# A change to a kernel

A Trainium2 kernel in raw Bass. Each change is traced through the code before it is run; then its result is given, and at the end why.

## The inputs

From the reference program:

~~~python
kernel_name = 'mk_dlrm_tower_d1_rec_r8_18a944'
~~~

The reference program's inputs, by name, type and shape:

~~~text
dense_ctx: float32 [512, 16]
ids: int32 [512, 32]
tbl_0: float32 [1250, 64]
tbl_1: float32 [12500, 64]
tbl_2: float32 [1250, 64]
tbl_3: float32 [1250, 64]
tbl_4: float32 [1000, 64]
tbl_5: float32 [1250, 64]
tbl_6: float32 [12500, 64]
tbl_7: float32 [1000, 64]
tbl_8: float32 [1000, 64]
tbl_9: float32 [12500, 64]
tbl_10: float32 [12500, 64]
tbl_11: float32 [125000, 64]
tbl_12: float32 [125000, 64]
tbl_13: float32 [125000, 64]
tbl_14: float32 [12500, 64]
tbl_15: float32 [1250, 64]
tbl_16: float32 [1000, 64]
tbl_17: float32 [1250, 64]
tbl_18: float32 [1250, 64]
tbl_19: float32 [1250, 64]
tbl_20: float32 [12500, 64]
tbl_21: float32 [12500, 64]
tbl_22: float32 [1250, 64]
tbl_23: float32 [1250, 64]
tbl_24: float32 [1250, 64]
tbl_25: float32 [1000, 64]
tbl_26: float32 [1250, 64]
tbl_27: float32 [1250, 64]
tbl_28: float32 [1250, 64]
tbl_29: float32 [1000, 64]
tbl_30: float32 [1250, 64]
tbl_31: float32 [1000, 64]
W_top1: float32 [512, 512]
b_top1: float32 [512]
W_top2: float32 [512, 256]
b_top2: float32 [256]
W_top3: float32 [256, 1]
L0_rec_kernel: float32 [64, 496, 64]
~~~

## The kernel

This version passes the check below.

~~~python
from contextlib import ExitStack
import numpy as np
import concourse.bass as bass
from concourse import mybir
from concourse.alu_op_type import AluOpType as ALU
F32, F32R, I32 = mybir.dt.float32, mybir.dt.float32r, mybir.dt.int32
ACT = mybir.ActivationFunctionType
P = 128
BATCH, FIELDS, EMBED = 512, 32, 64
DENSE, HID1, HID2 = 16, 512, 256
NB = BATCH // P
GROUPS = FIELDS // 2
PSUM_BANKS, BANK = 8, 512
BLOCKS = [(j, pair) for j in range(1, FIELDS) for pair in range((j + 1) // 2)]
NBLOCKS = len(BLOCKS)
UNIT = 2
UNITS = [(j, pair, min(UNIT, (j + 1) // 2 - pair)) for j in range(1, FIELDS)
         for pair in range(0, (j + 1) // 2, UNIT)]
NUNITS = len(UNITS)
FIRST_BLOCK = [sum(u[2] for u in UNITS[:k]) for k in range(NUNITS + 1)]
UNITS_THROUGH = [sum(u[0] <= j for u in UNITS) for j in range(FIELDS)]
CHUNK = 64
CHUNKS = NBLOCKS // CHUNK
STRIPS = 4
SEL_W = 62
K_GROUP = 16
K_GROUPS = NBLOCKS // K_GROUP
K_STAGES = 3
K_RING = 8
M_RING = 3
T_RING = 3
P_RING = 6
LAG = 2
EARLY = 10
def unit_of_block(t):
    return next(k for k in range(NUNITS) if FIRST_BLOCK[k + 1] > t)
OPERANDS_AFTER = {-1: [0, 1]}
for _f in range(2, FIELDS):
    _last = UNITS_THROUGH[_f - 1] - 1
    _first = UNITS_THROUGH[_f - 2]
    OPERANDS_AFTER.setdefault(_last if _f <= EARLY else (_first + _last) // 2, []).append(_f)
SPLIT_AFTER = {-1: [0, 1]}
for _g in range(2, K_GROUPS):
    _at = UNITS_THROUGH[_g - 1] - 1 if _g < K_RING else unit_of_block(K_GROUP * (_g - K_RING + 1) + 8)
    SPLIT_AFTER.setdefault(_at, []).append(_g)
def tower(nc, ids, tables, kernel_t, consts, w1, dense_t, b1, w2, b2, w3, y):
    ctx = ExitStack()
    with ctx:
        def sb(name, shape, dt=F32):
            return ctx.enter_context(nc.sbuf_tensor(name, shape, dt))
        def ps(name, shape):
            return ctx.enter_context(nc.psum_tensor(name, shape, F32))
        def sem(name):
            return ctx.enter_context(nc.semaphore(name))
        idx = sb("idx", [P, FIELDS * NB], I32)
        rows = sb("rows", [P, FIELDS, NB, EMBED])
        const = sb("const", [P, P + SEL_W])
        identity, selector = const[:, 0:P], const[:, P:P + SEL_W]
        rows_twice = sb("rows_twice", [P, 2, NB, 2, EMBED])
        e_pair = sb("e_pair", [P, GROUPS, BATCH])
        e_hi = sb("e_hi", [P, M_RING, BATCH], F32R)
        e_lo = sb("e_lo", [P, M_RING, BATCH], F32R)
        k_stage = sb("k_stage", [P, K_STAGES, K_GROUP // 2, P])
        k_split = sb("k_split", [P, K_RING * K_GROUP // 2, 2, P], F32R)
        prod = sb("prod", [P, P_RING, UNIT * BATCH])
        z_sb = sb("z_sb", [P, CHUNKS, BATCH])
        dense_sb = sb("dense_sb", [P, BATCH])
        w1_sb = sb("w1_sb", [P, CHUNKS + 1, HID1])
        w2_sb = sb("w2_sb", [P, HID1 // P, HID2])
        w3_sb = sb("w3_sb", [P, HID2 // P])
        b1_sb = sb("b1_sb", [P, HID1 // P])
        b2_sb = sb("b2_sb", [P, HID2 // P])
        h1_sb = rows[:, 0:8].rearrange("p (m f) t e -> p m (f t e)", m=4)
        h2_sb = rows[:, 8:12].rearrange("p (m f) t e -> p m (f t e)", m=2)
        y_sb = rows[0:1, 12:14].rearrange("p f t e -> p (f t e)")
        t_ps = ps("t_ps", [P, T_RING * UNIT, BANK])
        tr_ps = ps("tr_ps", [P, NB, P])
        z_ps = ps("z_ps", [P, BANK])
        ids_arrived = sem("ids_arrived")
        const_arrived = sem("const_arrived")
        weights_arrived = sem("weights_arrived")
        rows_arrived = [sem(f"rows_arrived_{f}") for f in range(FIELDS)]
        k_arrived = [sem(f"k_arrived_{s}") for s in range(K_STAGES)]
        k_hi_done = sem("k_hi_done")
        k_lo_done = sem("k_lo_done")
        doubled = sem("doubled")
        transposed = sem("transposed")
        e_hi_done = sem("e_hi_done")
        e_pair_done = sem("e_pair_done")
        e_lo_done = sem("e_lo_done")
        t_done = sem("t_done")
        prod_done = sem("prod_done")
        summed = sem("summed")
        z_done = sem("z_done")
        h1_ready, h1_act = sem("h1_ready"), sem("h1_act")
        h2_ready, h2_act = sem("h2_ready"), sem("h2_act")
        y_ready, y_done, y_stored = sem("y_ready"), sem("y_done"), sem("y_stored")
        block = ctx.enter_context(nc.Block())
        def halves(g):
            ring = (g % K_RING) * (K_GROUP // 2)
            at = slice(ring, ring + K_GROUP // 2)
            return g % K_STAGES, at, ((slice(0, 64), slice(64, 128), 0), (slice(64, 128), slice(0, 64), 1))
        def freed_units(g):
            return unit_of_block(K_GROUP * (g - K_RING + 1) - 1) + 1
        @block.sync
        def _(sp):
            sp.dma_start(idx[:], ids).then_inc(ids_arrived, 16)
            sp.dma_start(const[:], consts).then_inc(const_arrived, 16)
            for g in range(K_GROUPS):
                if g >= K_STAGES:
                    sp.wait_ge(k_lo_done, 2 * (g - K_STAGES + 1))
                n = K_GROUP // 2
                sp.dma_start(k_stage[:, g % K_STAGES], kernel_t[:, g * n:(g + 1) * n, :]).then_inc(
                    k_arrived[g % K_STAGES], 16)
                if g == K_STAGES:
                    for dst, src in ((w1_sb, w1), (w2_sb, w2), (w3_sb, w3), (b1_sb, b1), (b2_sb, b2),
                                     (dense_sb, dense_t)):
                        sp.dma_start(dst[:], src).then_inc(weights_arrived, 16)
            sp.wait_ge(y_done, 1)
            sp.dma_start(y, y_sb).then_inc(y_stored, 16)
            sp.wait_ge(y_stored, 16)
        @block.gpsimd
        def _(pool):
            pool.wait_ge(ids_arrived, 16)
            for f in range(FIELDS):
                for t in range(NB):
                    at = f * NB + t
                    nc.gpsimd.indirect_dma_start(
                        out=rows[:, f, t, :], out_offset=None, in_=tables[f],
                        in_offset=bass.IndirectOffsetOnAxis(ap=idx[:, at:at + 1], axis=0),
                    ).then_inc(rows_arrived[f], 16)
        @block.scalar
        def _(act):
            def operands(f):
                act.wait_ge(rows_arrived[f], 16 * NB)
                if f >= 2:
                    act.wait_ge(transposed, f - 1)
                nc.scalar.copy(rows_twice[:, f % 2],
                               rows[:, f].unsqueeze(2).broadcast_to([P, NB, 2, EMBED])).then_inc(doubled, 1)
                act.wait_ge(transposed, f + 1)
                half = slice(64 * (f % 2), 64 * (f % 2) + 64)
                nc.scalar.copy(e_pair[half, f // 2, :], tr_ps[half].rearrange("p t b -> p (t b)")).then_inc(
                    e_pair_done, 1)
                if f >= 1:
                    if f > M_RING:
                        act.wait_ge(t_done, UNITS_THROUGH[f - M_RING])
                    nc.scalar.copy(e_hi[:, f % M_RING, :], tr_ps[:].rearrange("p t b -> p (t b)")).then_inc(
                        e_hi_done, 1)
            def split(g):
                stage, at, parts = halves(g)
                act.wait_ge(k_arrived[stage], 16 * (g // K_STAGES + 1))
                if g >= K_RING:
                    act.wait_ge(t_done, freed_units(g))
                for here, _, col in parts:
                    nc.scalar.copy(k_split[here, at, col, :], k_stage[here, stage]).then_inc(k_hi_done, 1)
            for k in range(-1, NUNITS):
                for g in SPLIT_AFTER.get(k, ()):
                    split(g)
                for f in OPERANDS_AFTER.get(k, ()):
                    operands(f)
                done = FIRST_BLOCK[max(k - LAG, 0)] // CHUNK
                before = FIRST_BLOCK[max(k - 1 - LAG, 0)] // CHUNK
                for c in range(before, done):
                    act.wait_ge(summed, (c + 1) * CHUNK // STRIPS)
                    nc.scalar.copy(z_sb[:, c, :], z_ps[:]).then_inc(z_done, 1)
            act.wait_ge(summed, NBLOCKS // STRIPS)
            nc.scalar.copy(z_sb[:, CHUNKS - 1, :], z_ps[:]).then_inc(z_done, 1)
            act.wait_ge(weights_arrived, 16 * 6)
            for m in range(0, HID1 // P, 2):
                act.wait_ge(h1_ready, m + 1)
                nc.scalar.activation(h1_sb[:, m, :], t_ps[:, m, :], ACT.Relu, bias=b1_sb[:, m:m + 1]).then_inc(
                    h1_act, 1)
            act.wait_ge(h2_ready, 1)
            nc.scalar.activation(h2_sb[:, 0, :], t_ps[:, 4, :], ACT.Relu, bias=b2_sb[:, 0:1]).then_inc(h2_act, 1)
            act.wait_ge(y_ready, 1)
            nc.scalar.copy(y_sb, z_ps[0:1, :]).then_inc(y_done, 1)
        @block.vector
        def _(dve):
            def operands(f):
                if f >= 1:
                    dve.wait_ge(e_hi_done, f)
                    nc.vector.tensor_tensor(
                        e_lo[:, f % M_RING, :], tr_ps[:].rearrange("p t b -> p (t b)"),
                        e_hi[:, f % M_RING, :].bitcast(F32), ALU.subtract).then_inc(e_lo_done, 1)
            def split(g):
                stage, at, parts = halves(g)
                for n, (here, there, col) in enumerate(parts):
                    dve.wait_ge(k_hi_done, 2 * g + n + 1)
                    nc.vector.tensor_tensor(k_split[there, at, col, :], k_stage[here, stage],
                                            k_split[here, at, col, :].bitcast(F32),
                                            ALU.subtract).then_inc(k_lo_done, 1)
            for k in range(-1, NUNITS):
                if k >= 0:
                    j, pair, n = UNITS[k]
                    if pair + n == (j + 1) // 2 or pair == 0:
                        dve.wait_ge(e_pair_done, min(2 * (pair + n), j + 1))
                    if k >= P_RING:
                        dve.wait_ge(summed, -(-FIRST_BLOCK[k - P_RING + 1] // STRIPS))
                    dve.wait_ge(t_done, k + 1)
                    bank = UNIT * (k % T_RING)
                    nc.vector.tensor_tensor(
                        prod[:, k % P_RING, 0:n * BATCH], t_ps[:, bank:bank + n, :].rearrange("p n b -> p (n b)"),
                        e_pair[:, pair:pair + n, :].rearrange("p n b -> p (n b)"), ALU.mult).then_inc(prod_done, 1)
                for f in OPERANDS_AFTER.get(k, ()):
                    operands(f)
                for g in SPLIT_AFTER.get(k, ()):
                    split(g)
            dve.wait_ge(weights_arrived, 16 * 6)
            for m in range(1, HID1 // P, 2):
                dve.wait_ge(h1_ready, m + 1)
                nc.vector.tensor_scalar(h1_sb[:, m, :], t_ps[:, m, :], b1_sb[:, m:m + 1], 0.0, ALU.add,
                                        ALU.max).then_inc(h1_act, 1)
            dve.wait_ge(h2_ready, 2)
            nc.vector.tensor_scalar(h2_sb[:, 1, :], t_ps[:, 5, :], b2_sb[:, 1:2], 0.0, ALU.add,
                                    ALU.max).then_inc(h2_act, 1)
        @block.tensor
        def _(pe):
            def transpose(f):
                if f >= 1:
                    pe.wait_ge(e_pair_done, f)
                if f >= 2:
                    pe.wait_ge(e_lo_done, f - 1)
                pe.wait_ge(doubled, f + 1)
                for t in range(NB):
                    last = nc.tensor.transpose(tr_ps[:, t, :], rows_twice[:, f % 2, t].rearrange("p h e -> p (h e)"),
                                               identity)
                last.then_inc(transposed, 1)
            def sum_up(first):
                chunk, within = divmod(first, CHUNK)
                if chunk and not within:
                    pe.wait_ge(z_done, chunk)
                pe.wait_ge(prod_done, unit_of_block(first + STRIPS - 1) + 1)
                r = within // STRIPS
                for s in range(STRIPS):
                    k = unit_of_block(first + s)
                    col = (first + s - FIRST_BLOCK[k]) * BATCH
                    last = nc.tensor.matmul(
                        z_ps[32 * s:32 * s + 32, :], selector[:, SEL_W - 32 - 2 * r:SEL_W - 2 * r],
                        prod[:, k % P_RING, col:col + BATCH], start=(within == 0),
                        stop=(within == CHUNK - STRIPS))
                last.then_inc(summed, 1)
            pe.wait_ge(const_arrived, 16)
            sums = 0
            for k in range(-1, NUNITS):
                if k >= 0:
                    j, pair, n = UNITS[k]
                    if pair == 0:
                        pe.wait_ge(e_lo_done, j)
                    if k >= T_RING:
                        pe.wait_ge(prod_done, k - T_RING + 1)
                    for i in range(n):
                        t = FIRST_BLOCK[k] + i
                        if t % K_GROUP == 0:
                            pe.wait_ge(k_lo_done, 2 * (t // K_GROUP + 1))
                        tile = k_split[:, t // 2 % (K_RING * K_GROUP // 2), t % 2, :]
                        bank = t_ps[:, UNIT * (k % T_RING) + i, :]
                        nc.tensor.matmul(bank, tile, e_hi[:, j % M_RING, :], start=True, stop=False)
                        last = nc.tensor.matmul(bank, tile, e_lo[:, j % M_RING, :], start=False, stop=True)
                    last.then_inc(t_done, 1)
                for f in OPERANDS_AFTER.get(k, ()):
                    transpose(f)
                while sums + STRIPS <= FIRST_BLOCK[max(k - LAG + 1, 0)]:
                    sum_up(sums)
                    sums += STRIPS
            while sums < NBLOCKS:
                sum_up(sums)
                sums += STRIPS
            pe.wait_ge(weights_arrived, 16 * 6)
            pe.wait_ge(z_done, CHUNKS)
            for m in range(HID1 // P):
                cols = slice(m * P, (m + 1) * P)
                nc.tensor.matmul(t_ps[:, m, :], w1_sb[:, CHUNKS, cols], dense_sb[:], start=True, stop=False)
                for c in range(CHUNKS):
                    last = nc.tensor.matmul(t_ps[:, m, :], w1_sb[:, c, cols], z_sb[:, c, :], start=False,
                                            stop=(c == CHUNKS - 1))
                last.then_inc(h1_ready, 1)
            pe.wait_ge(h1_act, HID1 // P)
            for m in range(HID2 // P):
                for c in range(HID1 // P):
                    last = nc.tensor.matmul(t_ps[:, 4 + m, :], w2_sb[:, c, m * P:(m + 1) * P], h1_sb[:, c, :],
                                            start=(c == 0), stop=(c == HID1 // P - 1))
                last.then_inc(h2_ready, 1)
            pe.wait_ge(h2_act, HID2 // P)
            for c in range(HID2 // P):
                last = nc.tensor.matmul(z_ps[0:1, :], w3_sb[:, c:c + 1], h2_sb[:, c, :], start=(c == 0),
                                        stop=(c == HID2 // P - 1))
            last.then_inc(y_ready, 1)
def kernel(**inputs):
    import concourse.bacc as bacc
    from concourse.bass_utils import run_bass_kernel_spmd
    pair_index = {}
    for i in range(FIELDS):
        for j in range(i + 1, FIELDS):
            pair_index[i, j] = len(pair_index)
    ids = np.asarray(inputs["ids"]).reshape(NB, P, FIELDS).transpose(1, 2, 0).reshape(P, FIELDS * NB)
    k_in = np.asarray(inputs["L0_rec_kernel"])
    w1_in = np.asarray(inputs["W_top1"])
    k_t = np.zeros((P, NBLOCKS // 2, 2, EMBED), k_in.dtype)
    w1 = np.zeros((CHUNKS + 1, P, HID1), w1_in.dtype)
    for t, (j, pair) in enumerate(BLOCKS):
        for h in range(2):
            i = 2 * pair + h
            if i < j:
                n = pair_index[i, j]
                k_t[64 * (t % 2):64 * (t % 2) + 64, t // 2, h, :] = k_in[:, n, :]
                within = t % CHUNK
                w1[t // CHUNK, 32 * (within % STRIPS) + 2 * (within // STRIPS) + h] = w1_in[n]
    w1[CHUNKS, 0:DENSE] = w1_in[len(pair_index):]
    dense_in = np.asarray(inputs["dense_ctx"])
    dense_t = np.zeros((P, BATCH), dense_in.dtype)
    dense_t[0:DENSE] = dense_in.T
    consts = np.zeros((P, P + SEL_W), np.float32)
    consts[:, 0:P] = np.eye(P)
    consts[0:64, P + 30] = 1.0
    consts[64:128, P + 31] = 1.0
    arrays = {
        "ids": ids,
        **{f"table_{f}": np.asarray(inputs[f"tbl_{f}"]) for f in range(FIELDS)},
        "kernel_t": k_t.reshape(P, NBLOCKS // 2, 2 * EMBED),
        "consts": consts,
        "w1": w1.transpose(1, 0, 2),
        "dense_t": dense_t,
        "b1": np.asarray(inputs["b_top1"]).reshape(HID1 // P, P).T,
        "w2": np.asarray(inputs["W_top2"]).reshape(HID1 // P, P, HID2).transpose(1, 0, 2),
        "b2": np.asarray(inputs["b_top2"]).reshape(HID2 // P, P).T,
        "w3": np.asarray(inputs["W_top3"]).reshape(HID2 // P, P).T,
    }
    arrays = {n: np.ascontiguousarray(a) for n, a in arrays.items()}
    nc = bacc.Bacc("TRN2", target_bir_lowering=False, num_devices=1)
    ap = {n: nc.dram_tensor(n, a.shape, mybir.dt.from_np(a.dtype), kind="ExternalInput").ap()
          for n, a in arrays.items()}
    y = nc.dram_tensor("y", (1, BATCH), F32, kind="ExternalOutput").ap()
    tower(nc, ap["ids"], [ap[f"table_{f}"] for f in range(FIELDS)], ap["kernel_t"], ap["consts"], ap["w1"],
          ap["dense_t"], ap["b1"], ap["w2"], ap["b2"], ap["w3"], y)
    result = run_bass_kernel_spmd(nc, [arrays], core_ids=[0])
    return np.asarray(result.results[0]["y"]).reshape(BATCH, 1)
~~~

## The check

Each version is built for the chip and then run in the instruction-level simulator with its race detector on. The run must end, and the outputs must be finite and agree with the reference within bounds. A version can fail by a data race, a semaphore race, a deadlock, NaN or inf, wrong values, a read of memory that it has not written, or a refusal by the build. The simulator fills memory that was never written with NaN and refuses most reads of bytes that still belong to an earlier tile.

## Change 1, to the kernel above

~~~diff
--- before.py
+++ after.py
@@ -27,22 +27,35 @@
 K_GROUPS = NBLOCKS // K_GROUP
 K_STAGES = 3
 K_RING = 8
+ROW_RING = 16
 M_RING = 3
 T_RING = 3
-P_RING = 6
-LAG = 2
+COPY_RING = 2
+P_RING = 7
+LAG = 3
+POOL_SPLITS = 13
 EARLY = 10
 def unit_of_block(t):
     return next(k for k in range(NUNITS) if FIRST_BLOCK[k + 1] > t)
-OPERANDS_AFTER = {-1: [0, 1]}
+OPERANDS_AFTER, LO_AFTER = {-1: [0, 1]}, {-1: [0, 1]}
 for _f in range(2, FIELDS):
     _last = UNITS_THROUGH[_f - 1] - 1
-    _first = UNITS_THROUGH[_f - 2]
-    OPERANDS_AFTER.setdefault(_last if _f <= EARLY else (_first + _last) // 2, []).append(_f)
+    _middle = (UNITS_THROUGH[_f - 2] + _last) // 2
+    OPERANDS_AFTER.setdefault(_last if _f <= EARLY else _middle, []).append(_f)
+    LO_AFTER.setdefault(_last if _f <= EARLY else min(_middle + 2, _last), []).append(_f)
 SPLIT_AFTER = {-1: [0, 1]}
 for _g in range(2, K_GROUPS):
     _at = UNITS_THROUGH[_g - 1] - 1 if _g < K_RING else unit_of_block(K_GROUP * (_g - K_RING + 1) + 8)
     SPLIT_AFTER.setdefault(_at, []).append(_g)
+GATHERED = 24
+def on_pool(k):
+    return UNITS[k][0] >= GATHERED and k % 4 == 3
+def pool_units(k):
+    return sum(on_pool(i) for i in range(k + 1))
+def dve_units(k):
+    return k + 1 - pool_units(k)
+def split_on_pool(g):
+    return g >= POOL_SPLITS
 def tower(nc, ids, tables, kernel_t, consts, w1, dense_t, b1, w2, b2, w3, y):
     ctx = ExitStack()
     with ctx:
@@ -53,7 +66,7 @@
         def sem(name):
             return ctx.enter_context(nc.semaphore(name))
         idx = sb("idx", [P, FIELDS * NB], I32)
-        rows = sb("rows", [P, FIELDS, NB, EMBED])
+        rows = sb("rows", [P, ROW_RING, NB, EMBED])
         const = sb("const", [P, P + SEL_W])
         identity, selector = const[:, 0:P], const[:, P:P + SEL_W]
         rows_twice = sb("rows_twice", [P, 2, NB, 2, EMBED])
@@ -62,6 +75,7 @@
         e_lo = sb("e_lo", [P, M_RING, BATCH], F32R)
         k_stage = sb("k_stage", [P, K_STAGES, K_GROUP // 2, P])
         k_split = sb("k_split", [P, K_RING * K_GROUP // 2, 2, P], F32R)
+        t_copy = sb("t_copy", [P, COPY_RING, UNIT * BATCH])
         prod = sb("prod", [P, P_RING, UNIT * BATCH])
         z_sb = sb("z_sb", [P, CHUNKS, BATCH])
         dense_sb = sb("dense_sb", [P, BATCH])
@@ -83,13 +97,16 @@
         k_arrived = [sem(f"k_arrived_{s}") for s in range(K_STAGES)]
         k_hi_done = sem("k_hi_done")
         k_lo_done = sem("k_lo_done")
+        pool_lo_done = sem("pool_lo_done")
         doubled = sem("doubled")
         transposed = sem("transposed")
         e_hi_done = sem("e_hi_done")
         e_pair_done = sem("e_pair_done")
         e_lo_done = sem("e_lo_done")
         t_done = sem("t_done")
+        t_copied = sem("t_copied")
         prod_done = sem("prod_done")
+        pool_prod_done = sem("pool_prod_done")
         summed = sem("summed")
         z_done = sem("z_done")
         h1_ready, h1_act = sem("h1_ready"), sem("h1_act")
@@ -100,6 +117,20 @@
             ring = (g % K_RING) * (K_GROUP // 2)
             at = slice(ring, ring + K_GROUP // 2)
             return g % K_STAGES, at, ((slice(0, 64), slice(64, 128), 0), (slice(64, 128), slice(0, 64), 1))
+        def wait_for_lo(engine, g):
+            if split_on_pool(g):
+                engine.wait_ge(pool_lo_done, 2 * (g - POOL_SPLITS + 1))
+            else:
+                engine.wait_ge(k_lo_done, 2 * (g + 1))
+        def wait_for_sum(engine, k):
+            if k >= P_RING:
+                engine.wait_ge(summed, -(-FIRST_BLOCK[k - P_RING + 1] // STRIPS))
+        def split_lo(engine, g, done):
+            stage, at, parts = halves(g)
+            for n, (here, there, col) in enumerate(parts):
+                engine.wait_ge(k_hi_done, 2 * g + n + 1)
+                engine.tensor_tensor(k_split[there, at, col, :], k_stage[here, stage],
+                                     k_split[here, at, col, :].bitcast(F32), ALU.subtract).then_inc(done, 1)
         def freed_units(g):
             return unit_of_block(K_GROUP * (g - K_RING + 1) - 1) + 1
         @block.sync
@@ -108,7 +139,7 @@
             sp.dma_start(const[:], consts).then_inc(const_arrived, 16)
             for g in range(K_GROUPS):
                 if g >= K_STAGES:
-                    sp.wait_ge(k_lo_done, 2 * (g - K_STAGES + 1))
+                    wait_for_lo(sp, g - K_STAGES)
                 n = K_GROUP // 2
                 sp.dma_start(k_stage[:, g % K_STAGES], kernel_t[:, g * n:(g + 1) * n, :]).then_inc(
                     k_arrived[g % K_STAGES], 16)
@@ -123,20 +154,35 @@
         def _(pool):
             pool.wait_ge(ids_arrived, 16)
             for f in range(FIELDS):
+                if f >= ROW_RING:
+                    pool.wait_ge(doubled, f - ROW_RING + 1)
                 for t in range(NB):
                     at = f * NB + t
                     nc.gpsimd.indirect_dma_start(
-                        out=rows[:, f, t, :], out_offset=None, in_=tables[f],
+                        out=rows[:, f % ROW_RING, t, :], out_offset=None, in_=tables[f],
                         in_offset=bass.IndirectOffsetOnAxis(ap=idx[:, at:at + 1], axis=0),
                     ).then_inc(rows_arrived[f], 16)
+            for k in range(NUNITS):
+                for g in SPLIT_AFTER.get(k, ()):
+                    if split_on_pool(g):
+                        split_lo(nc.gpsimd, g, pool_lo_done)
+                if on_pool(k):
+                    j, pair, n = UNITS[k]
+                    pool.wait_ge(t_copied, pool_units(k))
+                    wait_for_sum(pool, k)
+                    nc.gpsimd.tensor_tensor(
+                        prod[:, k % P_RING, 0:n * BATCH], t_copy[:, pool_units(k) % COPY_RING, 0:n * BATCH],
+                        e_pair[:, pair:pair + n, :].rearrange("p n b -> p (n b)"), ALU.mult).then_inc(
+                            pool_prod_done, 1)
         @block.scalar
         def _(act):
-            def operands(f):
+            def double(f):
                 act.wait_ge(rows_arrived[f], 16 * NB)
                 if f >= 2:
                     act.wait_ge(transposed, f - 1)
                 nc.scalar.copy(rows_twice[:, f % 2],
-                               rows[:, f].unsqueeze(2).broadcast_to([P, NB, 2, EMBED])).then_inc(doubled, 1)
+                               rows[:, f % ROW_RING].unsqueeze(2).broadcast_to([P, NB, 2, EMBED])).then_inc(doubled, 1)
+            def operands(f):
                 act.wait_ge(transposed, f + 1)
                 half = slice(64 * (f % 2), 64 * (f % 2) + 64)
                 nc.scalar.copy(e_pair[half, f // 2, :], tr_ps[half].rearrange("p t b -> p (t b)")).then_inc(
@@ -146,6 +192,8 @@
                         act.wait_ge(t_done, UNITS_THROUGH[f - M_RING])
                     nc.scalar.copy(e_hi[:, f % M_RING, :], tr_ps[:].rearrange("p t b -> p (t b)")).then_inc(
                         e_hi_done, 1)
+                if f + 1 < FIELDS:
+                    double(f + 1)
             def split(g):
                 stage, at, parts = halves(g)
                 act.wait_ge(k_arrived[stage], 16 * (g // K_STAGES + 1))
@@ -153,7 +201,16 @@
                     act.wait_ge(t_done, freed_units(g))
                 for here, _, col in parts:
                     nc.scalar.copy(k_split[here, at, col, :], k_stage[here, stage]).then_inc(k_hi_done, 1)
+            double(0)
             for k in range(-1, NUNITS):
+                if k >= 0 and on_pool(k):
+                    n = UNITS[k][2]
+                    bank = UNIT * (k % T_RING)
+                    act.wait_ge(t_done, k + 1)
+                    if pool_units(k) > COPY_RING:
+                        act.wait_ge(pool_prod_done, pool_units(k) - COPY_RING)
+                    nc.scalar.copy(t_copy[:, pool_units(k) % COPY_RING, 0:n * BATCH],
+                                   t_ps[:, bank:bank + n, :].rearrange("p n b -> p (n b)")).then_inc(t_copied, 1)
                 for g in SPLIT_AFTER.get(k, ()):
                     split(g)
                 for f in OPERANDS_AFTER.get(k, ()):
@@ -182,29 +239,22 @@
                     nc.vector.tensor_tensor(
                         e_lo[:, f % M_RING, :], tr_ps[:].rearrange("p t b -> p (t b)"),
                         e_hi[:, f % M_RING, :].bitcast(F32), ALU.subtract).then_inc(e_lo_done, 1)
-            def split(g):
-                stage, at, parts = halves(g)
-                for n, (here, there, col) in enumerate(parts):
-                    dve.wait_ge(k_hi_done, 2 * g + n + 1)
-                    nc.vector.tensor_tensor(k_split[there, at, col, :], k_stage[here, stage],
-                                            k_split[here, at, col, :].bitcast(F32),
-                                            ALU.subtract).then_inc(k_lo_done, 1)
             for k in range(-1, NUNITS):
-                if k >= 0:
+                if k >= 0 and not on_pool(k):
                     j, pair, n = UNITS[k]
                     if pair + n == (j + 1) // 2 or pair == 0:
                         dve.wait_ge(e_pair_done, min(2 * (pair + n), j + 1))
-                    if k >= P_RING:
-                        dve.wait_ge(summed, -(-FIRST_BLOCK[k - P_RING + 1] // STRIPS))
+                    wait_for_sum(dve, k)
                     dve.wait_ge(t_done, k + 1)
                     bank = UNIT * (k % T_RING)
                     nc.vector.tensor_tensor(
                         prod[:, k % P_RING, 0:n * BATCH], t_ps[:, bank:bank + n, :].rearrange("p n b -> p (n b)"),
                         e_pair[:, pair:pair + n, :].rearrange("p n b -> p (n b)"), ALU.mult).then_inc(prod_done, 1)
-                for f in OPERANDS_AFTER.get(k, ()):
+                for f in LO_AFTER.get(k, ()):
                     operands(f)
                 for g in SPLIT_AFTER.get(k, ()):
-                    split(g)
+                    if not split_on_pool(g):
+                        split_lo(nc.vector, g, k_lo_done)
             dve.wait_ge(weights_arrived, 16 * 6)
             for m in range(1, HID1 // P, 2):
                 dve.wait_ge(h1_ready, m + 1)
@@ -229,7 +279,10 @@
                 chunk, within = divmod(first, CHUNK)
                 if chunk and not within:
                     pe.wait_ge(z_done, chunk)
-                pe.wait_ge(prod_done, unit_of_block(first + STRIPS - 1) + 1)
+                last_unit = unit_of_block(first + STRIPS - 1)
+                pe.wait_ge(prod_done, dve_units(last_unit))
+                if pool_units(last_unit):
+                    pe.wait_ge(pool_prod_done, pool_units(last_unit))
                 r = within // STRIPS
                 for s in range(STRIPS):
                     k = unit_of_block(first + s)
@@ -247,11 +300,14 @@
                     if pair == 0:
                         pe.wait_ge(e_lo_done, j)
                     if k >= T_RING:
-                        pe.wait_ge(prod_done, k - T_RING + 1)
+                        if on_pool(k - T_RING):
+                            pe.wait_ge(t_copied, pool_units(k - T_RING))
+                        else:
+                            pe.wait_ge(prod_done, dve_units(k - T_RING))
                     for i in range(n):
                         t = FIRST_BLOCK[k] + i
                         if t % K_GROUP == 0:
-                            pe.wait_ge(k_lo_done, 2 * (t // K_GROUP + 1))
+                            wait_for_lo(pe, t // K_GROUP)
                         tile = k_split[:, t // 2 % (K_RING * K_GROUP // 2), t % 2, :]
                         bank = t_ps[:, UNIT * (k % T_RING) + i, :]
                         nc.tensor.matmul(bank, tile, e_hi[:, j % M_RING, :], start=True, stop=False)
~~~

### Trace

1. Hunks in order.
- Constants: `ROW_RING` 16, `COPY_RING` 2, `P_RING` 6→7, `LAG` 2→3, `POOL_SPLITS` 13. `LO_AFTER` gives the e_lo work its own schedule, and `on_pool` selects units.
- `rows` shrinks to 16 slots. `t_copy` is new. Semaphores `pool_lo_done`, `t_copied` and `pool_prod_done` are new.
- Helpers `wait_for_lo`, `wait_for_sum` and `split_lo` are added, and sync uses `wait_for_lo`.
- GpSimd: gathers go through the ring, then it runs k_split lo parts and some products into `prod`.
- Scalar: `double` is separated and runs one field ahead. PSUM→`t_copy` copies are added.
- Vector: skips pool units, uses `LO_AFTER`, and drops groups 13 to 15.
- Tensor: `sum_up`, bank reuse and group waits follow the two counters.

2. Numbers. `UNITS_THROUGH[1..]` is 1,2,3,4,6,8,10,12,15,18,21,24,28,32,36,40,45,50,55,60,66,72,78,84 (index 24),91,98,105,112,120,128,136. That gives 136 units, 256 blocks and 16 groups. For j>=24, k is at least 78, so pool units are 79, 83, ..., 135 (15 units).

3. Space. Per partition `rows` loses 16384 B, `t_copy` adds 8192 B and `prod` adds 4096 B. The net is 4096 B less. `h1_sb` 0:8, `h2_sb` 8:12 and `y_sb` 12:14 still lie within 16 slots.

4. Row ring. Gather f overwrites field f-16. `pool.wait_ge(doubled, f - ROW_RING + 1)` gives, for f=16, doubled>=1 (field 0 copied), and for f=31, doubled>=16 (field 15 copied). Each field has its own arrival semaphore, complete at 64. Late writes of h1 into `rows` follow h1_ready; PE had waited `doubled` 32, and each double waited for its gather. That hazard is closed.

5. Can gathers block Pool compute, or Scalar, for ever? `double(f+1)` waits for gather f+1, which needs only doubled f-14. Gather 31 needs `double(15)`, run at the end of `operands(14)`, at unit (24+27)//2=25. Pool's first compute is group 13 after unit 57. No cycle.

6. Doubling ahead. `double(f+1)` writes slot (f+1)%2, last read by transpose f-1. It waits `transposed` f, and `operands(f)` had already waited f+1. At start `double(0)` precedes the loop, `operands(0)` ends with `double(1)`, and PE `transpose(1)` waits doubled 2. At f=31 no double follows. The total is 32.

7. e_lo later. For f=11 the middle is (15+17)//2=16 and LO_AFTER is min(18,17)=17. Vector reads `tr_ps` then; may PE overwrite it first? `transpose(12)` waits `e_lo_done` 11, so no. PE unit 18 (j=11, pair 0) also waits `e_lo_done` 11; Vector at 17 needs t_done 18, which unit 17 supplies. For f=31 the middle is 123, so lo comes at 125, before unit 128. Scalar and Vector do not meet on the tr_ps bank: Vector waits `e_hi_done`, and the next Scalar read needs the next transpose.

8. Splits. Group 13 comes after unit 57 (block 104), 14 after 65 and 15 after 74. Scalar writes the hi halves after `t_done` (group 13: block 95 is in unit 52, so 53), and Pool waits `k_hi_done` 27 and 28. So the ring slot of group 5 is free for Pool too. PE waits `pool_lo_done` 2, 4, 6. Sync never asks for group 13 or later, as its last request is 15-3=12, counted by `k_lo_done` 26. Vector's 13 groups give exactly 26.

9. Operand legality on Pool. Both `split_lo` inputs are SBUF with the same start partition; the output starts 64 partitions away. GpSimd touches no PSUM: products use `t_copy`, `e_pair` and `prod`. The Trainium skill's GPSIMD reference says cores work on their native 16 partitions for `tensor_tensor`, without stating a rule for a shifted output start. This is a residual doubt, with no line showing a refusal. No Pool instruction reads an earlier Pool output.

10. t_copy. For pool ordinal p the slot is p%2 on both sides. Scalar waits `pool_prod_done` p-2 when p>2: p=3 (unit 87) waits 1, which read slot 1; p=15 waits 13. Pool waits `t_copied` p. Both use width n*BATCH.

11. t_ps reuse. PE unit 82 follows pool unit 79: it waits `t_copied` 1. Unit 83 waits `prod_done` dve_units(80)=81-1=80, which is exactly Vector's count through 80. Unit 86 waits `t_copied` 2. Scalar and Vector read one bank only if k differs by 3, with a PE rewrite between.

12. prod ring. Unit k reuses k-7, whose blocks end before FIRST_BLOCK[k-6]. `wait_for_sum` asks for the ceiling of that over 4, on both engines. `sum_up` waits both counters at the last unit, so out-of-order finishing between Vector and Pool is covered. At the end these are 136-15=121 and 15.

13. Does removing the wait from pool units leave Vector's `e_pair` reads bare? Vector skips the final waits at 83, 111, 119, 127 and 135. Unit 77 waited 24 and unit 90 waited 26; for j=26 the last unit is 97 (Vector), and unit 104 waited 28. Vector units in j=29..31 reach pair 13 at most, fields up to 27. Covered.

14. Pool's `e_pair` reads carry no explicit wait. Unit 119 needs fields 28 and 29: its `t_copied` follows t_done 120, and PE at unit 115 did transpose(30), waiting `e_pair_done` 30. Unit 127 is covered by transpose(31) at 123, with 31. Unit 135 needs field 31, and no engine waits `e_pair_done` 32. However Scalar writes `e_pair` 31 in `operands(31)` at 123 and performs the copy that increments `t_copied` 15 at 135. The Trainium skill's PSUM page says the Scalar queue is strict FIFO and engine-attached increments fire on completion, so the later copy's count stands for the earlier write. Besides, that copy waits t_done 136, behind `e_lo_done` 31 and so behind `e_hi_done` 31, an increment on the copy after it. Ordered, though only through Scalar's order.

15. Deadlock through LAG 3. PE at iteration K starts chunk c+1 only if FIRST_BLOCK[K-2]>=64(c+1)+4. Units hold at most 2 blocks, so FIRST_BLOCK[K-4]>=64(c+1), and Scalar's z copy sits at iteration K-1 or earlier. Scalar there waits at most t_done K, already issued by PE. Conversely Scalar at k' needs sums PE makes by iteration k'-1, whose units need `t_copied` from k'-4 or before.
For products, the sum needed by k reaches at most FIRST_BLOCK[k-6]+3. For pool-range units that is at most FIRST_BLOCK[k-4], summed in PE iteration k-2. Its product inputs are units up to k-5. For k=7, summed 1 needs four blocks, reached at PE iteration 5. No cycle.

16. Tail. PE writes h1 banks after `z_done` 4, behind all sums and thus all products and t_copy reads.

17. Forecast. No fault was found. The riskiest access is Pool's read of `e_pair` field 31 at unit 135, closed by `pool.wait_ge(t_copied, pool_units(k))` with Scalar's FIFO order. The shifted output partitions on GpSimd are the second doubt. The version is expected to pass.

Verdict before the run: it passes the check (chance of passing: 80 in 100).

### Result

The version failed with a data race.

~~~text
RaceCondition: Serialization hazard (Pool instruction with Q7 core 4 reading SBUF partitions 64-79 then Pool instruction with Q7 core 0 reading SBUF partitions 64-79): the earlier instruction completes at semaphore $125 >= 64 and engine Pool has only waited for $125 >= 0 when the current instruction issues; two Q7 cores both reading, or both writing, the same 16 SBUF partitions at the same time can corrupt data and hang the Pool engine (seen on trn2 hardware). Make the Pool engine wait for the earlier instruction's completion before it issues the current one.
Earlier instruction:
I-377 :  PL DMACopy out=[dt.float32@rows_set+1728:[[4096, 128], [1, 64]]] in=[dt.float32@table_22_set:[[64, 1250], [1, 64]], dt.int32@idx_set+91:[[128, 128], [1, 1]], R[Pool_last_index_375]] queue=qPoolDynamic mode=Copy oob_is_err=True cce_op=AluOpType.bypass single_packet=False ant_dge_precooked=False  update:S[rows_arrived_22]+=16
Current instruction:
I-498 :  PL TensorTensor wait:S[k_hi_done]>=28 out=[dt.float32r@k_split_set+10368:[[16384, 64], [256, 8], [1, 128]]] in=[dt.float32@k_stage_set+197632:[[3072, 64], [1, 1024]], dt.float32@k_split_set+1058944:[[16384, 64], [256, 8], [1, 128]]] op=AluOpType.subtract  update:S[pool_lo_done]++1
~~~

## Trying a fix

I-377 is the fourth gather of field 22 (idx column 22*4+3 = 91); its full count is 64. I-498 is the second `split_lo` part of group 13: its inputs start at partition 64, so core 0 reads 64-79, which core 4 reads for the gather. Scalar's `split(13)` at unit 57 precedes `operands(21)`, so `k_hi_done` 28 carries arrivals only through `double(21)`. Fields 22 to 31 are unordered. Moving these half-partition splits onto Pool set it off. A repair that keeps these splits on Pool can supply every gather's completion before the first split. The reverse step has the same slip: unit 79's 128-partition product puts core 4 on 64-79, while only groups through 9 are needed by PE then, so `pool_lo_done` 6 is unwaited. Waits at these two transitions keep the work on Pool.

~~~diff
--- before.py
+++ after.py
@@ -163,4 +163,6 @@
                         in_offset=bass.IndirectOffsetOnAxis(ap=idx[:, at:at + 1], axis=0),
                     ).then_inc(rows_arrived[f], 16)
+            for f in range(FIELDS):
+                pool.wait_ge(rows_arrived[f], 16 * NB)
             for k in range(NUNITS):
                 for g in SPLIT_AFTER.get(k, ()):
@@ -169,4 +171,5 @@
                 if on_pool(k):
                     j, pair, n = UNITS[k]
+                    pool.wait_ge(pool_lo_done, 2 * (K_GROUPS - POOL_SPLITS))
                     pool.wait_ge(t_copied, pool_units(k))
                     wait_for_sum(pool, k)
~~~

Each field's four gathers add 64, so the first loop orders all of them before any split. The last gather needs only `doubled` 16, reached after unit 25, so no cycle arises. Groups 13 to 15 are issued after units 57, 65 and 74 and add exactly 6 before unit 79, so the second wait can end. No space changes. A remaining risk is Pool's read of `e_pair`, ordered only through Scalar's later copies, or another hazard that the first message hid. Chance of passing: 84 in 100.

The patched version passed the check.

The run confirms the cause: with all 32 `rows_arrived` waits in front, the message is gone. The try's "before the first split" is stricter than the rule: only the second part of group 13 has to follow the gathers, since the first part's inputs start at partition 0, as the `idx` reads do. The run does not prove the `pool_lo_done` wait, which no run tested alone, and the patched version was not run on a chip. The patch cures the fault and keeps groups 13 to 15 on Pool. It gives up any overlap of Pool compute with unfinished gathers, and of the first product with the splits.

## Why change 1 failed

The message supplies the rule: two Q7 cores must not both read, or both write, the same 16 partitions at once. The Trainium skill's GPSIMD reference adds that consecutive Pool instructions are no barrier between cores. Before the change Pool issued only gathers, whose `idx` reads all start at partition 0, and Vector did every split. A chip could be harmed too: the message says that such an overlap can corrupt data and hang the Pool engine.

The trace in hindsight. Step 9 went wrong. It noted "the output starts 64 partitions away", left this as a "residual doubt" about legality, and closed with "No Pool instruction reads an earlier Pool output". That tests only read-after-write. It never asked which core serves each input, nor whether the gathers were still running. It also took "native 16 partitions" as fixed, although both inputs of the second part start at 64.

Step 5 looked at the gathers only for deadlock, and step 4 tracked their bytes in `rows`, not their use of the cores. Step 17 then found no fault and called the `e_pair` read at unit 135 the riskiest access, though that read is ordered and the second part of group 13 was not. The printed code showed no Pool wait on `rows_arrived`, and `halves(g)` gives `slice(64, 128)` as an input.

The splits against the full-width product at unit 79 are a further pair of the same kind, which the run of the failing version did not reach. In that version PE is the engine that waits on `pool_lo_done`, for group 13 first at block 208 (j=28), while unit 79 is j=24. The patched version closes the pair with its second wait.

To carry over. When compute moves to Pool beside gathers or other Pool work, map each operand's start partition to Q7 cores. For every overlap of 16 partitions by different cores, both reading or both writing, find a wait, direct or through another engine, on the earlier instruction's completion, or an explicit drain of Pool between the two.
